# A change to a kernel

A Trainium2 kernel in raw Bass. Each change is traced through the code before it is run; then its result is given, and at the end why.

## The inputs

From the reference program:

~~~python
kernel_name = 'mk_recurrent_d1_jaxref_r4_1ce301'
~~~

The reference program's inputs, by name, type and shape:

~~~text
L0_attn_x: float32 [2, 2048, 256]
L0_attn_W_qkv: float32 [768, 256]
L0_attn_W_proj: float32 [256, 256]
L0_attn_b_proj: float32 [256]
L0_attn_ln_gamma: float32 [256]
L0_attn_ln_beta: float32 [256]
L0_attn_spatial_centers: float32 [256, 2]
L0_ffn_wqkv: float32 [2, 256, 1536]
L0_ffn_q_scale: float32 [2, 64]
L0_ffn_k_scale: float32 [2, 64]
L0_ffn_wo: float32 [2, 512, 256]
L0_ffn_ln_g: float32 [2, 256]
L0_ffn_ln_b: float32 [2, 256]
L0_ffn_w1: float32 [2, 256, 1364]
L0_ffn_b1: float32 [2, 1364]
L0_ffn_w2: float32 [2, 682, 256]
L0_ffn_b2: float32 [2, 256]
~~~

## The kernel

This version passes the check below. Parts that the changes do not touch are left out, as marked.

~~~python
from contextlib import ExitStack
import numpy as np
import concourse.bass as bass
from concourse import mybir
P = 128
F32 = mybir.dt.float32
BF16 = mybir.dt.bfloat16
ALU = mybir.AluOpType
ACT = mybir.ActivationFunctionType
AX = mybir.AxisListType
RMAX = bass.bass_isa.ReduceOp.max
BANK = 512
B, N, D = 2, 2048, 256
T = B * N
HEADS, HD = 16, 16
SCALE = float(HD) ** -0.5
PTS = 256
LN_EPS = 1e-5
CHUNK = 512
NCHUNK = T // CHUNK
JT = CHUNK // P
NMB = 2 * D // P
QC = N // CHUNK
KB = N // P
STEPS = B * QC * KB
GROUPS = B * QC
PARTS = 3
TERM_ROWS = 6 * HD
SHIFT_ROWS = 2
CT = 32
AUG = TERM_ROWS + SHIFT_ROWS
LEAD = KB + 10
MSTEP = 13
PRING = 16
SRING = 3
ST_USES = STEPS + GROUPS
PAIRS = STEPS // 2
PV_USES = KB // 4 * 2
PVH = GROUPS * PV_USES
VW = 32
LAYERS = 2
WINDOW = 128
NWIN = N // WINDOW
LH, LD = 8, 64
COLS = 64
INNER = LH * LD
PAIR = P // LD
NPAIR = LH // PAIR
HID = int(D * 4 * 2 / 3)
HB = 6
FULL = HID // P
REST = HID - FULL * P
SHARED = 2 * FULL
SHARED_ROWS = 64 + REST
PLAIN_SPOT = ((2, 0), (2, 1), (3, 0), (3, 1), (3, 2))
U_WAITS = {0: 2, 2: 3, 3: 4, 4: 6}
HIDDEN_COLS = SHARED * P + SHARED_ROWS
QK_SCALE = 8.0
NORM_MIN = 1e-12
MASKED = 1e25
ITEMS = LAYERS * B
DIST_MIN = 1e-6
BIAS_STRENGTH = 0.1
PV_PLAN = {10: (0, 0, 0), 12: (0, 0, 1), 14: (0, 4, 0), 0: (-1, 4, 1),
           2: (-1, 8, 0), 4: (-1, 8, 1), 6: (-1, 12, 0), 7: (-1, 12, 1)}
HALF = CHUNK // 2
SUMS_STEP = 7
FIRST_STEP = 9
def build(nc, x, wqkT, wvT, wpT, b_proj, gamma, beta, centers, centersT, wqkv, qk_gain, qk_gain_swapped, rotary,
          wo, ln_gain, ln_bias, w1, b1, w2, b2, out):
    xT_dram = nc.dram_tensor("xT_scratch", (2, P, T), F32, kind="Internal").ap()
    q_dram = nc.dram_tensor("q_parts", (HEADS, HD, PARTS, T), BF16, kind="Internal").ap()
    k_dram = nc.dram_tensor("k_parts", (HEADS, HD, PARTS, T), BF16, kind="Internal").ap()
    res_dram = nc.dram_tensor("res_scratch", (T, D), F32, kind="Internal").ap()
    acc_dram = nc.dram_tensor("acc_scratch", (B, HEADS, P, N), F32, kind="Internal").ap()
    with ExitStack() as top:
        def sem(name):
            return top.enter_context(nc.semaphore(name))
        banks = top.enter_context(nc.psum_tensor("banks", [P, 8, BANK], F32))
        def keep(name, shape, dt):
            return top.enter_context(nc.sbuf_tensor(name, shape, dt))
        ident = keep("ident", [P, P], F32)
        identb = keep("identb", [P, P], BF16)
        wqkv_sb = keep("wqkv_sb", [P, LAYERS, 2, 3 * INNER], F32)
        w1_sb = keep("w1_sb", [P, LAYERS, 2, HIDDEN_COLS], F32)
        w2_sb = keep("w2_sb", [P, LAYERS, HB, D], F32)
        wp_sb = keep("wp_sb", [P, 2, D], F32)
        b1_sb = keep("b1_sb", [P, LAYERS, SHARED + 1], F32)
        b2_sb = keep("b2_sb", [P, LAYERS, 2], F32)
        lng_sb = keep("lng_sb", [P, LAYERS, 2], F32)
        lnb_sb = keep("lnb_sb", [P, LAYERS, 2], F32)
        gains = keep("gains", [P, LAYERS, 4, LD], F32)
        early = ExitStack()
        def sb(name, shape, dt):
            return early.enter_context(nc.sbuf_tensor(name, shape, dt))
        wqk_sb = sb("wqk_sb", [P, 2, 2 * D], F32)
        wv_sb = sb("wv_sb", [P, 2, D], F32)
        gamma_sb = sb("gamma_sb", [P, D], F32)
        beta_sb = sb("beta_sb", [P, D], F32)
        bproj_sb = sb("bproj_sb", [P, D], F32)
        crow = sb("crow", [P, 2, PTS], F32)
        ccol = sb("ccol", [P, 3, 2], F32)
        dist = sb("dist", [P, 3, PTS], F32)
        dtmp = sb("dtmp", [P, 3, PTS], F32)
        bias_exp = sb("bias_exp", [P, 3, PTS], F32)
        dmax = sb("dmax", [P, 8], F32)
        v_all = sb("v_all", [P, T // P, D], F32)
        q_aug = sb("q_aug", [P, B, N], BF16)
        k_aug = sb("k_aug", [P, B, N], BF16)
        v_cur = sb("v_cur", [P, B, KB, VW], F32)
        pair_max = sb("pair_max", [P, 2, QC, 2], F32)
        row_max = sb("row_max", [P, QC], F32)
        shift = sb("shift", [P, QC, SHIFT_ROWS], BF16)
        phase1 = ExitStack()
        def pb(name, shape, dt):
            return phase1.enter_context(nc.sbuf_tensor(name, shape, dt))
        x_in = pb("x_in", [P, 2, JT, D], F32)
        xn = pb("xn", [P, 2, JT, D], F32)
        xn2 = pb("xn2", [P, JT, D], F32)
        xnT = pb("xnT", [P, 2, 2, CHUNK], F32)
        stats = pb("stats", [P, JT, 6], F32)
        total = pb("total", [P, JT, 2], F32)
        between = pb("between", [P, JT], F32)
        mean = pb("mean", [P, 2, JT], F32)
        variances = pb("variances", [P, 2, 2, JT], F32)
        roots = pb("roots", [P, 2, 2, JT], F32)
        rstd = pb("rstd", [P, 2, 2, JT], F32)
        ratio = pb("ratio", [P, 2, JT], F32)
        rest = pb("rest", [P, NMB, CHUNK], F32)
        parts = pb("parts", [P, NMB, PARTS, CHUNK], BF16)
        phase1.close()
        probs = sb("probs", [P, PRING, CHUNK], F32)
# ... lines 133 to 135 left out
        def fb(name, shape, dt=F32):
            return late.enter_context(nc.sbuf_tensor(name, shape, dt))
# ... lines 138 to 141 left out
        one = fb("one", [P, 1])
# ... lines 143 to 173 left out
        wo_sb = fb("wo_sb", [P, LAYERS, NPAIR, D])
        late.close()
        consts_in = sem("consts_in")
        dist_in = sem("dist_in")
        pool_const = sem("pool_const")
        minus_set = sem("minus_set")
        identb_set = sem("identb_set")
        dist_step = sem("dist_step")
        dist_sqrt = sem("dist_sqrt")
        dist_red = sem("dist_red")
        dist_scale = sem("dist_scale")
        dist_exp = sem("dist_exp")
        bias_ready = sem("bias_ready")
# ... lines 187 to 203 left out
        v_saved = sem("v_saved")
# ... lines 205 to 209 left out
        aug_loaded = [sem(f"aug_loaded{b}") for b in range(B)]
        v_copied = sem("v_copied")
        st_ready = sem("st_ready")
        smax_ready = sem("smax_ready")
        smax_read = sem("smax_read")
        max_step = sem("max_step")
        shift_ready = sem("shift_ready")
        shift_saved = sem("shift_saved")
        prob_ready = sem("prob_ready")
        bias_done = sem("bias_done")
        pv_done = sem("pv_done")
        acc_saved = sem("acc_saved")
        acc_stored = sem("acc_stored")
        phase1_end = sem("phase1_end")
# ... lines 224 to 291 left out
        def at(i, k, n=1, per=1):
            return i * (ITEMS * per) + (k * per + n)
        def parts_of(k):
            return (k // B) % LAYERS, k % B
        def lanes(b):
            return 4 * b
        def place(hh):
            return hh // 4 * 4 + hh % 2 * 2 + hh // 2 % 2
        def head_at(p):
            return p // 4 * 4 + p % 2 * 2 + p // 2 % 2
        def places(n):
            first = 0 if n == 0 else LH // 2
            return range(first, first + LH // 2)
        def is_final(k):
            return k % ITEMS >= ITEMS - B
        def final_of(i, k):
            return i * B + k % B
        def written_out():
            yield 0, 0, True
# ... lines 311 to 315 left out
        def chunks(engine):
            with engine.Fori(0, NCHUNK // 2 - 1) as it:
                for u in range(2):
                    yield it * 2 + u, it, u, True, True
            for u in range(2):
                yield NCHUNK - 2 + u, NCHUNK // 2 - 1, u, u == 0, False
        def ring(h, use):
            return (h * ST_USES + use) % SRING
        def use_of(step):
            return step + (step + KB - MSTEP - 1) // KB
        def turns():
            yield 0, range(FIRST_STEP), False
            for h in range(HEADS - 1):
                yield h, range(FIRST_STEP, FIRST_STEP + STEPS), False
            yield HEADS - 1, range(FIRST_STEP, STEPS + SUMS_STEP + 1), True
        block = top.enter_context(nc.Block())
        NCONST = 4
        AUG_LOADS = 16 * 12
        LN_STEPS = 6
        FF_WEIGHTS = 16 * 12
        @block.sync
        def _(sp):
            xv = x.rearrange("b (c j p) d -> (b c) p j d", p=P, j=JT)
            def load(c, half):
                sp.dma_start(x_in[:, half], xv[c]).then_inc(x_loaded[half], 16)
# ... lines 341 to 360 left out
            def load_aug(h, b):
                for dram, aug, first, single in ((q_dram, q_aug, 0, 0), (k_dram, k_aug, 1, 2)):
                    src = dram[bass.ds(h, 1), :, :, b * N:(b + 1) * N][0].rearrange("d s t -> s d t")
                    for row, part, n in ((0, first, 2), (2, single, 1), (3, 0, 3)):
                        for s_ in range(n):
                            sp.dma_start(aug[(row + s_) * HD:(row + s_ + 1) * HD, b, :], src[part + s_]
                                         ).then_inc(aug_loaded[b], 16)
# ... lines 368 to 405 left out
            def load_weights(group):
                if group == 0:
                    sp.dma_start(wqkv_sb[:], wqkv.rearrange("l (k p) e -> p l k e", p=P)).then_inc(ff_weights, 16)
                elif group == 2:
                    sp.dma_start(w1_sb[:], w1.rearrange("l (k p) e -> p l k e", p=P)).then_inc(ff_weights, 16)
                elif group == 4:
                    sp.dma_start(w2_sb[:], w2.rearrange("l (j p) e -> p l j e", p=P)).then_inc(ff_weights, 16)
                    sp.dma_start(wp_sb[:], wpT.rearrange("(k p) e -> p k e", p=P)).then_inc(ff_weights, 16)
                elif group == 5:
                    sp.dma_start(b1_sb[:], b1).then_inc(ff_weights, 16)
                    sp.dma_start(b2_sb[:], b2).then_inc(ff_weights, 16)
                    sp.dma_start(lng_sb[:], ln_gain).then_inc(ff_weights, 16)
                    sp.dma_start(lnb_sb[:], ln_bias).then_inc(ff_weights, 16)
                elif group == 6:
                    for k, src in ((0, qk_gain), (1, qk_gain_swapped)):
                        for l in range(LAYERS):
                            sp.dma_start(gains[:, l, k::2, :], src[l].partition_broadcast(P)
                                         ).then_inc(ff_weights, 16)
            def store_sums(h, group):
                b, qc = group // QC, group % QC
                sp.wait_ge(acc_saved, h * GROUPS + (group + 2))
                sp.dma_start(acc_dram[b, bass.ds(h, 1), :, qc * CHUNK:(qc + 1) * CHUNK][0], acc_sb[:]
                             ).then_inc(acc_stored, 16)
            def load_window(w, b):
                sp.dma_start(xT[:, 0, b, :, 1:], xT_dram[:, :, bass.ds(w * WINDOW + b * N, WINDOW)]
                             .rearrange("k p t -> p k t")).then_inc(x_window[b], 16)
            def heads():
                yield 0, 1
                with nc.sync.Fori(1, HEADS - 1) as h:
                    yield h, nc.sync.snap(h + 1)
            for h, next_head in heads():
                for group in range(GROUPS):
                    if isinstance(h, int):
                        load_weights(group)
                    if group == QC - 1:
                        sp.wait_ge(st_ready, h * ST_USES + (STEPS // 2 + GROUPS // 2 + 1))
                        load_aug(next_head, 0)
                    if group == GROUPS - 1:
                        sp.wait_ge(st_ready, h * ST_USES + (ST_USES + 1))
                        load_aug(next_head, 1)
                    store_sums(h, group)
            for group in range(GROUPS):
                store_sums(HEADS - 1, group)
                if group == QC - 1:
                    for b in range(B):
                        load_window(0, b)
                    sp.dma_start(tables[:], rotary[0]).then_inc(tables_in, 16)
            for b in range(B):
                sp.wait_ge(aug_loaded[b], AUG_LOADS * HEADS)
            sp.wait_ge(acc_stored, 16 * HEADS * GROUPS + 16)
            sp.wait_ge(phase2_end, 4)
            sp.dma_start(wo_sb[:], wo.rearrange("l (k p) e -> p l k e", p=P)).then_inc(wo_in, 16)
# ... lines 458 to 466 left out
            def load_finals(i):
                for b in range(B):
                    sp.wait_ge(result_stored[b], i * 16 + 16)
                    sp.dma_start(x_win[:, b], x[b, bass.ds(i * WINDOW, WINDOW), :]).then_inc(final_in[b], 16)
                    sp.dma_start(res_win[:, b], res_dram[bass.ds(i * WINDOW + b * N, WINDOW), :]).then_inc(final_in[b], 16)
            def store(i, b):
                sp.wait_ge(result_ready, i * B + (b + 1))
                sp.dma_start(out[b, bass.ds(i * WINDOW, WINDOW), :], s_win[:, b]).then_inc(result_stored[b], 16)
# ... lines 475 to 502 left out
        def _(pool):
            nc.gpsimd.memset(ident[:], 0.0).then_inc(pool_const, 1)
            pool.wait_ge(pool_const, 1)
            nc.gpsimd.affine_select(out=ident[:], in_=ident[:], compare_op=ALU.not_equal, fill=1.0, base=0,
                                    pattern=[[-1, P]], channel_multiplier=1).then_inc(pool_const, 1)
            nc.gpsimd.memset(v_cur[:], 0.0).then_inc(v_copied, 1)
            pool.wait_ge(v_copied, 1)
            nc.gpsimd.memset(v_cur[:, :, :, HD:VW], 1.0).then_inc(v_copied, 1)
            pool.wait_ge(v_copied, 2)
            nc.gpsimd.memset(k_aug[TERM_ROWS:AUG], -1.0).then_inc(minus_set, 1)
            pool.wait_ge(minus_set, 1)
            pool.wait_ge(consts_in, 16 * NCONST)
            nc.gpsimd.tensor_tensor(beta_sb[:], beta_sb[:], bproj_sb[:], ALU.add).then_inc(res_step, 1)
            for c, it, u, ahead, ahead2 in chunks(nc.gpsimd):
                for mb in range(NMB):
                    if mb == 1:
                        pool.wait_ge(res_step, 1)
                        pool.wait_ge(xn2_ready, c + 1)
                        nc.gpsimd.tensor_tensor(xn2[:], xn2[:], beta_sb[:].unsqueeze(1).to_broadcast([P, JT, D]),
                                                ALU.add).then_inc(res_ready, 1)
                    pool.wait_ge(part2, c * NMB + (mb + 1))
                    nc.gpsimd.tensor_tensor(parts[:, mb, 2 if mb < 2 else 0], rest[:, mb], parts[:, mb, 1],
                                            ALU.subtract).then_inc(part3, 1)
                if not ahead2 and not ahead:
                    pool.wait_ge(dist_red, 1)
                    nc.gpsimd.partition_all_reduce(dmax[:, 1:2], dmax[:, 0:1], P, RMAX).then_inc(dist_red, 1)
            pool.wait_ge(v_copied, 2)
            pool.wait_ge(v_saved, NCHUNK + 1)
            def copy_values(h, b):
                nc.gpsimd.tensor_copy(v_cur[:, b, :, 0:HD],
                                      v_all[:, b * KB:(b + 1) * KB, bass.ds(h * HD, HD)]).then_inc(v_copied, 1)
            def apply_bias(h, b):
                for kb in range(3):
                    step = b * QC * KB + kb
                    pool.wait_ge(prob_ready, h * STEPS + (step + 2))
                    rows = P if kb < 2 else 1
                    tile = probs[0:rows, step % PRING, 1:PTS + 1]
                    nc.gpsimd.tensor_tensor(tile, tile, bias_exp[0:rows, kb, :], ALU.mult).then_inc(bias_done, 1)
            def split_max(h, group):
                pool.wait_ge(smax_read, h * PAIRS + ((group + 1) * (PAIRS // GROUPS) + 2))
                pool.wait_ge(shift_saved, h * GROUPS + group)
                for q in range(QC):
                    last = nc.gpsimd.tensor_scalar(row_max[:, q:q + 1], pair_max[:, group % 2, q, 0:1],
                                                   pair_max[:, group % 2, q, 1:2], None, ALU.max)
                last.then_inc(max_step, 1)
                pool.wait_ge(max_step, h * (2 * GROUPS) + (2 * group + 1))
                nc.gpsimd.tensor_copy(shift[:, :, 0], row_max[:]).then_inc(max_step, 1)
                pool.wait_ge(max_step, h * (2 * GROUPS) + (2 * group + 2))
                nc.gpsimd.tensor_tensor(shift[:, :, 1], row_max[:], shift[:, :, 0], ALU.subtract).then_inc(shift_ready, 1)
            def serve_head(h, next_head):
                apply_bias(h, 0)
                split_max(h, 1)
                pool.wait_ge(pv_done, h * PVH + 1)
                copy_values(h, 1)
                for group in range(2, QC + 1):
                    split_max(h, group)
                apply_bias(h, 1)
                if next_head is not None:
                    pool.wait_ge(pv_done, h * PVH + (PVH // 2 + 1))
                    copy_values(next_head, 0)
                for group in range(QC + 1, GROUPS + (next_head is not None)):
                    split_max(h, group)
            copy_values(0, 0)
            pool.wait_ge(bias_ready, 1)
            for h in range(HEADS):
                serve_head(h, h + 1 if h + 1 < HEADS else None)
            pool.wait_ge(bias_done, HEADS * 6)
            nc.gpsimd.memset(xT[:, 1], 0.0).then_inc(ff_const, 1)
            nc.gpsimd.memset(xT[:, 0, :, :, 0:1], 0.0).then_inc(ff_const, 1)
            nc.gpsimd.memset(x1T[:], 0.0).then_inc(ff_const, 1)
            nc.gpsimd.memset(half_power[:], -0.5).then_inc(ff_const, 1)
            nc.gpsimd.memset(one[:], 1.0).then_inc(ff_const, 1)
            nc.gpsimd.memset(mask_prev[:], 0.0).then_inc(ff_const, 1)
            nc.gpsimd.memset(mask[:, 0:WINDOW], MASKED).then_inc(ff_const, 1)
# ... lines 577 to 583 left out
            def rotary_table(l):
                nc.gpsimd.tensor_tensor(tab[:, l], tables[:], gains[:, l], ALU.mult).then_inc(tab_ready, 1)
# ... lines 586 to 596 left out
            def move(dst, src):
                shape = src.shape
                ones = one[:]
                while len(ones.shape) < len(shape):
                    ones = ones.unsqueeze(1)
                return nc.gpsimd.tensor_tensor(dst, src, ones.to_broadcast(shape), ALU.mult)
            def invert_norms(i, k, sums, first, last):
                b = k % B
                norm = norms[:, b, first:last]
                pool.wait_ge(norm_sums, at(i, k, sums, 4))
                nc.gpsimd.tensor_tensor(norm, norm, half_power[:, 0:last - first], ALU.pow).then_inc(inv_norms, 1)
            def invert_k(i, k):
                invert_norms(i, k, 2, LH, 2 * LH)
            def invert_q(i, k, n):
                invert_norms(i, k, 4, n * (LH // 2), (n + 1) * (LH // 2))
# ... lines 612 to 618 left out
            def carry_keys(i, k):
                l, b = parts_of(k)
                pool.wait_ge(scores_done, at(i, k, 2, 2))
                move(kT[:, l, b, :, 0:WINDOW], kT[:, l, b, :, WINDOW:]).then_inc(k_carried, 1)
            def widen_sums(i, k):
                b = k % B
                pool.wait_ge(inv_rows, at(i, k))
                nc.gpsimd.tensor_tensor(oT[:, b].rearrange("p j (r d) -> p (j r) d", d=LD),
                                        row_sums[:, b].unsqueeze(2).to_broadcast([P, LH, LD]),
                                        one[:].unsqueeze(1).to_broadcast([P, LH, LD]), ALU.mult).then_inc(widened, 1)
            def invert_deviation(i, k):
                b = k % B
                pool.wait_ge(var_done, at(i, k))
                nc.gpsimd.tensor_tensor(fmv[:, b, 1:2], fmv[:, b, 1:2], half_power[:, 0:1],
                                        ALU.pow).then_inc(rstd_done, 1)
            def carry_inputs(i, k):
                l, b = parts_of(k)
                pool.wait_ge(x1_ready, at(i, k))
                move(xT[:, l, b, :, 0:1], xT[:, l, b, :, WINDOW:]).then_inc(x_carried, 1)
            def carry_values(i, k):
                l, b = parts_of(k)
                pool.wait_ge(o_done, at(i, k))
                move(vw[:, l, b, 0], vw[:, l, b, 1]).then_inc(v_carried, 1)
            def carry_hidden(i, k):
                l, b = parts_of(k)
                pool.wait_ge(h_done, at(i, k))
                move(x1T[:, l, b, :, 0:1], x1T[:, l, b, :, WINDOW:]).then_inc(x1_carried, 1)
            def next_table(i, k):
                pool.wait_ge(q_crossed, at(i, k + 1))
                pool.wait_ge(tables_in, i * 16 + (16 * (k // ITEMS) + 32))
                rotary_table(k // B % LAYERS)
# ... lines 650 to 702 left out
        def _(act):
            nc.scalar.sem_inc(v_saved, 1)
            def root(c, u):
                act.wait_ge(ln_var, c + 1)
                nc.scalar.activation(roots[:, u], variances[:, u], ACT.Sqrt).then_inc(ln_sqrt, 1)
            def keep_xT(c, u):
                act.wait_ge(xT_done, c + 1)
                nc.scalar.copy(xnT[:, u], banks[:, 0:2, :]).then_inc(xnT_ready, 1)
            def first_part(c, mb):
                act.wait_ge(parts_stored[mb], c * 16 + 16)
                act.wait_ge(qk_done, c * NMB + (mb + 1))
                nc.scalar.copy(parts[:, mb, 0 if mb < 2 else 2], banks[:, 2 + mb, :]).then_inc(part1, 1)
            def second_part(c, mb):
                act.wait_ge(rest_ready, (c + 1) * NMB + (mb + 1))
                nc.scalar.copy(parts[:, mb, 1], rest[:, mb]).then_inc(part2, 1)
            root(0, 0)
            keep_xT(0, 0)
            root(1, 1)
            for c, it, u, ahead, ahead2 in chunks(nc.scalar):
# ... lines 722 to 736 left out
                    root(c + 2, u)
                second_part(c, 3)
                act.wait_ge(v_done, c + 2)
                nc.scalar.copy(v_all[:, bass.ds(c * JT, JT), :],
                               banks[:, 6:8, :].rearrange("p a (j d) -> p (a j) d", d=D)).then_inc(v_saved, 1)
            act.wait_ge(phase1_end, 1)
            def save_shift(group, bank):
                b, qc = (group // QC) % B, group % QC
                nc.scalar.copy(q_aug[TERM_ROWS:AUG, b, qc * CHUNK:(qc + 1) * CHUNK],
                               banks[TERM_ROWS:AUG, bank, 0:CHUNK // 2].bitcast(BF16)).then_inc(shift_saved, 1)
            def save_sums(h, group):
                act.wait_ge(pv_done, h * PVH + ((group + 1) * PV_USES + 1))
                act.wait_ge(acc_stored, (h * GROUPS + group) * 16 + 16)
                nc.scalar.copy(acc_sb[:], banks[:, 3, :]).then_inc(acc_saved, 1)
            nc.scalar.sem_inc(prob_ready, 1)
            nc.scalar.sem_inc(acc_saved, 1)
            act.wait_ge(st_ready, 1)
            save_shift(0, 0)
            act.wait_ge(dist_scale, 1)
            nc.scalar.activation(bias_exp[:], dist[:], ACT.Exp, scale=dmax[:, 4:5]).then_inc(dist_exp, 1)
            for h, steps, ends in turns():
                for step in steps:
                    group, kb, use = step // KB, step % KB, use_of(step)
                    if ends and step >= STEPS:
                        if step == STEPS + SUMS_STEP:
                            save_sums(h, group - 1)
                        continue
                    act.wait_ge(st_ready, h * ST_USES + (use + 2 - (ends and step > STEPS - KB + MSTEP)))
                    act.wait_ge(pv_done, h * PVH + (1 if step < PRING else (step - PRING) // 4 * 2 + 3))
                    nc.scalar.activation(probs[:, step % PRING, :], banks[:, ring(h, use), :], ACT.Exp,
                                         scale=SCALE).then_inc(prob_ready, 1)
                    if kb == MSTEP and not (ends and group + 1 == GROUPS):
                        act.wait_ge(st_ready, h * ST_USES + (use + 3))
                        save_shift(group + 1, ring(h, use + 1))
                    if kb == SUMS_STEP and group > 0:
                        save_sums(h, group - 1)
            act.wait_ge(acc_saved, HEADS * GROUPS + 1)
            act.wait_ge(prob_ready, HEADS * STEPS + 1)
            act.wait_ge(shift_saved, HEADS * GROUPS)
            nc.scalar.sem_inc(phase2_end, 1)
            act.wait_ge(phase2_end, 4)
            act.wait_ge(ff_const, 10)
            act.wait_ge(ff_weights, FF_WEIGHTS)
            nc.scalar.sem_inc(y_kept, B)
            def square(i, k, n):
                b = k % B
                act.wait_ge(qk_ready, at(i, k, 2 - n, 2))
                if n == 0:
                    act.wait_ge(q_crossed, at(i, k))
                nc.scalar.activation(squares[:, b, n], banks[:, lanes(b) + n, :], ACT.Square).then_inc(squares_done, 1)
            def keep_v(i, k):
                l, b = parts_of(k)
                act.wait_ge(v_ready, at(i, k))
                act.wait_ge(v_carried, at(i, k))
                nc.scalar.copy(vw[:, l, b, 1], banks[:, lanes(b) + 3, :]).then_inc(v_kept, 1)
            def keep_q(i, k):
                b = k % B
                act.wait_ge(qkT_done, at(i, k))
                nc.scalar.copy(qT[:, b].rearrange("p j (r t) -> p r j t", r=2),
                               banks[:, lanes(b) + 1:lanes(b) + 3, D:2 * D]
                               .rearrange("p r (j t) -> p r j t", t=LD)).then_inc(qT_kept, 1)
# ... lines 798 to 823 left out
            def keep_spread(i, k):
                b = k % B
                act.wait_ge(spread_done, at(i, k))
                nc.scalar.copy(oT[:, b], banks[:, lanes(b) + 2, :]).then_inc(spread_kept, 1)
            def keep_normed(i, k):
                l, b = parts_of(k)
# ... lines 830 to 847 left out
            def keep_branch(i, k):
                b = k % B
                act.wait_ge(y_done, final_of(i, k) + 1)
                nc.scalar.activation(silu[:, b], banks[:, lanes(b) + 2, 0:D], ACT.Tanh, scale=0.5).then_inc(tanh_done, 1)
                nc.scalar.mul(y_tok[:, b], banks[:, lanes(b) + 2, 0:D], 0.5).then_inc(y_kept, 1)
# ... lines 853 to 878 left out
        def _(dve):
            def norm_stats(c, u):
                for j in range(JT):
                    last = nc.vector.bn_stats(stats[:, j, :], x_in[:, u, j, :])
                last.then_inc(ln_step, 1)
# ... lines 884 to 907 left out
            def residual(c, u):
                dve.wait_ge(res_stored, c * 16 + 16)
                dve.wait_ge(ln_step, c * LN_STEPS + 6)
                dve.wait_ge(xn_ready, c + 1)
                for j in range(JT):
                    last = nc.vector.scalar_tensor_tensor(xn2[:, j, :], xn[:, u, j, :], ratio[:, u, j:j + 1],
                                                          gamma_sb[:], ALU.mult, ALU.mult)
                last.then_inc(xn2_ready, 1)
            def split_rest(c, mb):
                dve.wait_ge(part1, c * NMB + (mb + 1))
                nc.vector.tensor_tensor(rest[:, mb], banks[:, 2 + mb, :], parts[:, mb, 0 if mb < 2 else 2],
                                        ALU.subtract).then_inc(rest_ready, 1)
            nc.vector.sem_inc(rest_ready, NMB)
            dve.wait_ge(pool_const, 2)
            nc.vector.tensor_copy(identb[:], ident[:]).then_inc(identb_set, 1)
            for u in range(2):
                dve.wait_ge(x_loaded[u], 16)
                norm_stats(u, u)
                norm_variance(u, u)
                norm_apply(u, u)
            dve.wait_ge(consts_in, 16 * NCONST)
            for c, it, u, ahead, ahead2 in chunks(nc.vector):
                split_rest(c, 0)
                residual(c, u)
                if not ahead:
                    dve.wait_ge(dist_step, 3)
                    nc.vector.tensor_tensor(dist[:], dist[:], dtmp[:], ALU.add).then_inc(dist_step, 2)
# ... lines 935 to 958 left out
            def max_pair(h, t):
                group, q, half = t // (PAIRS // GROUPS), (t // 2) % QC, t % 2
                if t % (PAIRS // GROUPS) == 0 and h * GROUPS + group >= 2:
                    dve.wait_ge(max_step, 2 * (h * GROUPS + group - 2) + 1)
                dve.wait_ge(smax_ready, h * PAIRS + (t + 1))
                nc.vector.tensor_reduce(pair_max[:, group % 2, q, half:half + 1],
                                        banks[:, 4 + 2 * (t % 2):6 + 2 * (t % 2), :],
                                        AX.XY, ALU.max).then_inc(smax_read, 1)
            def first_shift():
                dve.wait_ge(smax_read, PAIRS // GROUPS + 2)
                nc.vector.tensor_tensor(row_max[:], pair_max[:, 0, :, 0], pair_max[:, 0, :, 1], ALU.max
                                        ).then_inc(max_step, 1)
                dve.wait_ge(max_step, 1)
                nc.vector.tensor_copy(shift[:, :, 0], row_max[:]).then_inc(max_step, 1)
                dve.wait_ge(max_step, 2)
                nc.vector.tensor_tensor(shift[:, :, 1], row_max[:], shift[:, :, 0], ALU.subtract).then_inc(shift_ready, 1)
            nc.vector.sem_inc(smax_read, 2)
            for t in range(PAIRS // GROUPS):
                max_pair(0, t)
            first_shift()
            dve.wait_ge(dist_red, 2)
            nc.vector.tensor_scalar(dmax[:, 2:3], dmax[:, 1:2], DIST_MIN, None, ALU.max).then_inc(dist_step, 1)
            nc.vector.tensor_scalar(dmax[:, 3:4], dmax[:, 1:2], DIST_MIN, -BIAS_STRENGTH, ALU.is_gt,
                                    ALU.mult).then_inc(dist_step, 1)
            dve.wait_ge(dist_step, 7)
            nc.vector.reciprocal(dmax[:, 5:6], dmax[:, 2:3]).then_inc(dist_step, 1)
            dve.wait_ge(dist_step, 8)
            nc.vector.tensor_tensor(dmax[:, 4:5], dmax[:, 5:6], dmax[:, 3:4], ALU.mult).then_inc(dist_scale, 1)
            for t in range(PAIRS // GROUPS, LEAD // 2):
                max_pair(0, t)
            dve.wait_ge(dist_exp, 1)
            nc.vector.memset(bias_exp[0:1, 0, :], 1.0).then_inc(bias_ready, 1)
            for h, steps, ends in turns():
                for step in steps:
                    tile = step + LEAD
                    if ends and tile >= STEPS:
                        continue
                    if tile % 2 == 1:
                        max_pair(h, tile // 2)
            dve.wait_ge(smax_read, HEADS * PAIRS + 2)
            nc.vector.sem_inc(phase2_end, 1)
            dve.wait_ge(phase2_end, 4)
            dve.wait_ge(ff_const, 10)
            dve.wait_ge(ff_weights, FF_WEIGHTS)
            nc.vector.sem_inc(sum_ready, B)
            nc.vector.sem_inc(x2_ready, B)
# ... lines 1005 to 1031 left out
            def turn_k(i, k):
                b = k % B
                dve.wait_ge(k_crossed, at(i, k))
                nc.vector.tensor_tensor(turned[:, b, 1], turned[:, b, 1], crossed[:, b, 1], ALU.add).then_inc(k_added, 1)
# ... lines 1036 to 1065 left out
            def invert_rows(i, k):
                b = k % B
                dve.wait_ge(rows_added, at(i, k))
                dve.wait_ge(exp_done, at(i, k, 2, 2))
                nc.vector.reciprocal(row_sums[:, b], row_sums[:, b]).then_inc(inv_rows, 1)
# ... lines 1071 to 1119 left out
            def invert_heads(i, k):
                b = k % B
                dve.wait_ge(heads_added, final_of(i, k) + 1)
                inverse = heads_win[:, b, 1, :, 0, :]
                nc.vector.reciprocal(inverse, inverse).then_inc(heads_inv, 1)
# ... lines 1125 to 1178 left out
        def _(pe):
            pe.wait_ge(pool_const, 2)
            nc.tensor.sem_inc(v_done, 1)
            def transpose_x(c, u):
# ... lines 1183 to 1213 left out
            pe.wait_ge(v_saved, NCHUNK + 1)
            def max_tile(before, t):
                pair, b, q, kq = t // 2, (t // (QC * KB)) % B, (t // (N // BANK)) % KB, t % (N // BANK)
                if t % 2 == 0:
                    pe.wait_ge(smax_read, before + (pair + 1))
                for m in range(0, P, CT):
                    last = nc.tensor.matmul(banks[m:m + CT, 4 + t % 4, :],
                                            q_aug[0:TERM_ROWS, b, q * P + m:q * P + m + CT],
                                            k_aug[0:TERM_ROWS, b, kq * BANK:(kq + 1) * BANK], start=True, stop=True)
                if t % 2 == 1:
                    last.then_inc(smax_ready, 1)
            def bank_free(h, use):
                if h * ST_USES + use < SRING:
                    return
                if use < SRING:
                    h, use = h - 1, use + ST_USES
                group, kb = divmod(use - SRING, KB + 1)
                if kb == MSTEP + 1:
                    pe.wait_ge(shift_saved, h * GROUPS + (group + 2))
                else:
                    pe.wait_ge(prob_ready, h * STEPS + (group * KB + kb - (kb > MSTEP) + 2))
            def shift_rows(h, group, use):
                pe.wait_ge(shift_ready, h * GROUPS + (group + 1))
                bank_free(h, use)
                if h == 0 and group == 0:
                    pe.wait_ge(identb_set, 1)
                for j in range(JT):
                    last = nc.tensor.transpose(
                        banks[TERM_ROWS:AUG, ring(h, use), j * P // 2:(j + 1) * P // 2].bitcast(BF16),
                        shift[:, j, :], identb[:])
                last.then_inc(st_ready, 1)
            def scores_to_exp(h, step):
                group, kb, use = step // KB, step % KB, use_of(step)
                b, qc = (group // QC) % B, group % QC
                if kb == 0:
                    pe.wait_ge(shift_saved, h * GROUPS + (group + 1))
                bank_free(h, use)
                for m in range(0, P, CT):
                    last = nc.tensor.matmul(banks[m:m + CT, ring(h, use), :],
                                            k_aug[0:AUG, b, kb * P + m:kb * P + m + CT],
                                            q_aug[0:AUG, b, qc * CHUNK:(qc + 1) * CHUNK], start=True, stop=True)
                last.then_inc(st_ready, 1)
            def weighted(h, group, first, half):
                b = group // QC
                if first == 0 and half == 0:
                    pe.wait_ge(acc_saved, h * GROUPS + (group + 1))
                    pe.wait_ge(v_copied, h * 2 + (3 + b))
                    if group % QC == 0:
                        pe.wait_ge(bias_done, h * 6 + (b * 3 + 3))
                if half == 0:
                    pe.wait_ge(prob_ready, h * STEPS + (group * KB + first + 5))
                cols = slice(half * HALF, (half + 1) * HALF)
                for g in range(4):
                    last = nc.tensor.matmul(banks[CT * g:CT * g + VW, 3, cols], v_cur[:, b, first + g, :],
                                            probs[:, (group * KB + first + g) % PRING, cols],
                                            start=(first == 0 and half == 0), stop=(first == KB - 4),
                                            skip_group_check=True)
                last.then_inc(pv_done, 1)
            nc.tensor.sem_inc(pv_done, 1)
            pe.wait_ge(aug_loaded[0], AUG_LOADS)
            for t in range(KB):
                max_tile(0, t)
            shift_rows(0, 0, 0)
            for t in range(KB, LEAD):
                max_tile(0, t)
            pe.wait_ge(minus_set, 1)
            for h, steps, ends in turns():
                for step in steps:
                    group, kb = step // KB, step % KB
                    if not (ends and step >= STEPS):
                        scores_to_exp(h, step)
                    ago, first, half = PV_PLAN.get(kb, (-2 * GROUPS, 0, 0))
                    if group + ago >= 0:
                        weighted(h, group + ago, first, half)
                    pair = (step + LEAD) // 2
                    if step % 2 == 1 and not (ends and pair >= PAIRS):
                        if pair == PAIRS // 2:
                            pe.wait_ge(aug_loaded[1], h * AUG_LOADS + AUG_LOADS)
                        if pair == PAIRS:
                            pe.wait_ge(aug_loaded[0], h * AUG_LOADS + 2 * AUG_LOADS)
                        for t in (2 * pair, 2 * pair + 1):
                            max_tile(h * PAIRS, t)
                    if kb == MSTEP and not (ends and group + 1 >= GROUPS):
                        shift_rows(h, group + 1, use_of(step) + 1)
            pe.wait_ge(pv_done, HEADS * PVH + 1)
            nc.tensor.sem_inc(phase2_end, 1)
            pe.wait_ge(prob_ready, HEADS * STEPS + 1)
            pe.wait_ge(acc_saved, HEADS * GROUPS + 1)
            pe.wait_ge(smax_read, HEADS * PAIRS + 2)
            pe.wait_ge(ff_const, 10)
            pe.wait_ge(ff_weights, FF_WEIGHTS)
            def in_halves(out, stationary, moving, start, stop):
                cols = stationary.shape[-1]
                for first in range(0, cols, COLS):
                    size = min(COLS, cols - first)
                    last = nc.tensor.matmul(out[first:first + size], stationary[:, first:first + size], moving,
                                            start=start, stop=stop)
                return last
# ... lines 1312 to 1325 left out
            def project_v(i, k):
# ... lines 1327 to 1332 left out
                last.then_inc(v_ready, 1)
            def turn_rows(b, at_col, tile):
                for r in range(2):
                    rows = slice(r * LD, (r + 1) * LD)
# ... lines 1337 to 1497 left out
_INS = {
# ... lines 1499 to 1532 left out
def swapped(a):
    return np.concatenate([a[..., LD // 2:], a[..., :LD // 2]], axis=-1)
def by_block(a, blocks, size):
    return a.reshape(a.shape[0], blocks, size).transpose(2, 0, 1)
def hidden_columns(a):
    plain, gates = a[..., :HID], a[..., HID:]
    gap = np.zeros(a.shape[:-1] + (64 - REST,), dtype=a.dtype)
    return np.concatenate([plain[..., :FULL * P], gates[..., :FULL * P], plain[..., FULL * P:], gap,
                           gates[..., FULL * P:]], axis=-1)
def hidden_rows(a):
    columns = hidden_columns(a)
    padded = np.pad(columns, ((0, 0), (0, (SHARED + 1) * P - HIDDEN_COLS)))
    return by_block(padded, SHARED + 1, P)
def kernel(**inputs):
# ... lines 1547 to 1552 left out
    for name, lay in _INS.items():
        a = _np.ascontiguousarray(lay(inputs))
        arrays[f"in_{name}"] = a
        args.append(nc.dram_tensor(f"in_{name}", a.shape, _mybir.dt.from_np(a.dtype), kind="ExternalInput").ap())
    out = nc.dram_tensor("out_0", (B, N, D), F32, kind="ExternalOutput").ap()
# ... lines 1558 to 1561 left out
~~~

## The check

Each version is built for the chip and then run in the instruction-level simulator with its race detector on. The run must end, and the outputs must be finite and agree with the reference within bounds. A version can fail by a data race, a semaphore race, a deadlock, NaN or inf, wrong values, a read of memory that it has not written, or a refusal by the build. The simulator fills memory that was never written with NaN and refuses most reads of bytes that still belong to an earlier tile. The race detector takes semaphore waits and drains, with what follows from them, as order. Queue order serves between TensorE's matmuls and transposes, except in the row-tile case below; on another engine it does not order a compute instruction's write after an earlier compute instruction's read, whatever the distance. It also counts as data races, when nothing orders them, two engines on one PSUM bank and 32-partition quadrant, reads included; two matmuls from different row tiles of one tiling mode into one bank and quadrant; and two Pool instructions in which different Q7 cores both read or both write the same 16 partitions, the cores being counted from each operand's start partition. A wait on an engine's compute instruction covers its earlier compute instructions. Most reads of SBUF or PSUM bytes last written under another tensor's name are refused, padding included.

## Change 1, to the kernel above

~~~diff
--- before.py
+++ after.py
@@ -30,10 +30,10 @@
 CT = 32
 AUG = TERM_ROWS + SHIFT_ROWS
 LEAD = KB + 10
-MSTEP = 13
+TURN = 32
+TURNS = P // TURN
 PRING = 16
 SRING = 3
-ST_USES = STEPS + GROUPS
 PAIRS = STEPS // 2
 PV_USES = KB // 4 * 2
 PVH = GROUPS * PV_USES
@@ -80,7 +80,6 @@
         def keep(name, shape, dt):
             return top.enter_context(nc.sbuf_tensor(name, shape, dt))
         ident = keep("ident", [P, P], F32)
-        identb = keep("identb", [P, P], BF16)
         wqkv_sb = keep("wqkv_sb", [P, LAYERS, 2, 3 * INNER], F32)
         w1_sb = keep("w1_sb", [P, LAYERS, 2, HIDDEN_COLS], F32)
         w2_sb = keep("w2_sb", [P, LAYERS, HB, D], F32)
@@ -110,7 +109,8 @@
         v_cur = sb("v_cur", [P, B, KB, VW], F32)
         pair_max = sb("pair_max", [P, 2, QC, 2], F32)
         row_max = sb("row_max", [P, QC], F32)
-        shift = sb("shift", [P, QC, SHIFT_ROWS], BF16)
+        shift = sb("shift", [P, QC, TURN], BF16)
+        shift_rows = sb("shift_rows", [P, QC, TURN], BF16)
         phase1 = ExitStack()
         def pb(name, shape, dt):
             return phase1.enter_context(nc.sbuf_tensor(name, shape, dt))
@@ -177,7 +177,7 @@
         dist_in = sem("dist_in")
         pool_const = sem("pool_const")
         minus_set = sem("minus_set")
-        identb_set = sem("identb_set")
+        shift_zeroed = sem("shift_zeroed")
         dist_step = sem("dist_step")
         dist_sqrt = sem("dist_sqrt")
         dist_red = sem("dist_red")
@@ -214,6 +214,7 @@
         smax_read = sem("smax_read")
         max_step = sem("max_step")
         shift_ready = sem("shift_ready")
+        shift_turned = sem("shift_turned")
         shift_saved = sem("shift_saved")
         prob_ready = sem("prob_ready")
         bias_done = sem("bias_done")
@@ -319,10 +320,8 @@
                     yield it * 2 + u, it, u, True, True
             for u in range(2):
                 yield NCHUNK - 2 + u, NCHUNK // 2 - 1, u, u == 0, False
-        def ring(h, use):
-            return (h * ST_USES + use) % SRING
-        def use_of(step):
-            return step + (step + KB - MSTEP - 1) // KB
+        def ring(h, step):
+            return (h * STEPS + step) % SRING
         def turns():
             yield 0, range(FIRST_STEP), False
             for h in range(HEADS - 1):
@@ -438,10 +437,10 @@
                     if isinstance(h, int):
                         load_weights(group)
                     if group == QC - 1:
-                        sp.wait_ge(st_ready, h * ST_USES + (STEPS // 2 + GROUPS // 2 + 1))
+                        sp.wait_ge(st_ready, h * STEPS + STEPS // 2)
                         load_aug(next_head, 0)
                     if group == GROUPS - 1:
-                        sp.wait_ge(st_ready, h * ST_USES + (ST_USES + 1))
+                        sp.wait_ge(st_ready, h * STEPS + STEPS)
                         load_aug(next_head, 1)
                     store_sums(h, group)
             for group in range(GROUPS):
@@ -511,6 +510,8 @@
             pool.wait_ge(v_copied, 2)
             nc.gpsimd.memset(k_aug[TERM_ROWS:AUG], -1.0).then_inc(minus_set, 1)
             pool.wait_ge(minus_set, 1)
+            nc.gpsimd.memset(shift[:], 0.0).then_inc(shift_zeroed, 1)
+            pool.wait_ge(shift_zeroed, 1)
             pool.wait_ge(consts_in, 16 * NCONST)
             nc.gpsimd.tensor_tensor(beta_sb[:], beta_sb[:], bproj_sb[:], ALU.add).then_inc(res_step, 1)
             for c, it, u, ahead, ahead2 in chunks(nc.gpsimd):
@@ -539,9 +540,8 @@
                     tile = probs[0:rows, step % PRING, 1:PTS + 1]
                     nc.gpsimd.tensor_tensor(tile, tile, bias_exp[0:rows, kb, :], ALU.mult).then_inc(bias_done, 1)
             def split_max(h, group):
-                pool.wait_ge(smax_read, h * PAIRS + ((group + 1) * (PAIRS // GROUPS) + 2))
-                pool.wait_ge(shift_saved, h * GROUPS + group)
                 for q in range(QC):
+                    pool.wait_ge(smax_read, h * PAIRS + (group * (PAIRS // GROUPS) + 2 * (q + 1) + 2))
                     last = nc.gpsimd.tensor_scalar(row_max[:, q:q + 1], pair_max[:, group % 2, q, 0:1],
                                                    pair_max[:, group % 2, q, 1:2], None, ALU.max)
                 last.then_inc(max_step, 1)
@@ -549,6 +549,16 @@
                 nc.gpsimd.tensor_copy(shift[:, :, 0], row_max[:]).then_inc(max_step, 1)
                 pool.wait_ge(max_step, h * (2 * GROUPS) + (2 * group + 2))
                 nc.gpsimd.tensor_tensor(shift[:, :, 1], row_max[:], shift[:, :, 0], ALU.subtract).then_inc(shift_ready, 1)
+                save_shift(h, group)
+            def save_shift(h, group):
+                b, qc = (group // QC) % B, group % QC
+                cols = q_aug[TERM_ROWS:AUG, b, qc * CHUNK:(qc + 1) * CHUNK].rearrange("s (j g c) -> s j g c", j=JT,
+                                                                                      c=TURN)
+                pool.wait_ge(shift_turned, h * GROUPS + (group + 1))
+                for g in range(TURNS):
+                    nc.gpsimd.tensor_copy(cols[:, :, g, :], shift_rows[g * TURN:g * TURN + SHIFT_ROWS]
+                                          ).then_inc(shift_saved, 1)
+                    pool.wait_ge(shift_saved, (h * GROUPS + group) * TURNS + (g + 1))
             def serve_head(h, next_head):
                 apply_bias(h, 0)
                 split_max(h, 1)
@@ -563,10 +573,13 @@
                 for group in range(QC + 1, GROUPS + (next_head is not None)):
                     split_max(h, group)
             copy_values(0, 0)
+            pool.wait_ge(v_copied, 3)
+            save_shift(0, 0)
             pool.wait_ge(bias_ready, 1)
             for h in range(HEADS):
                 serve_head(h, h + 1 if h + 1 < HEADS else None)
             pool.wait_ge(bias_done, HEADS * 6)
+            pool.wait_ge(shift_saved, HEADS * GROUPS * TURNS)
             nc.gpsimd.memset(xT[:, 1], 0.0).then_inc(ff_const, 1)
             nc.gpsimd.memset(xT[:, 0, :, :, 0:1], 0.0).then_inc(ff_const, 1)
             nc.gpsimd.memset(x1T[:], 0.0).then_inc(ff_const, 1)
@@ -740,39 +753,29 @@
                 nc.scalar.copy(v_all[:, bass.ds(c * JT, JT), :],
                                banks[:, 6:8, :].rearrange("p a (j d) -> p (a j) d", d=D)).then_inc(v_saved, 1)
             act.wait_ge(phase1_end, 1)
-            def save_shift(group, bank):
-                b, qc = (group // QC) % B, group % QC
-                nc.scalar.copy(q_aug[TERM_ROWS:AUG, b, qc * CHUNK:(qc + 1) * CHUNK],
-                               banks[TERM_ROWS:AUG, bank, 0:CHUNK // 2].bitcast(BF16)).then_inc(shift_saved, 1)
             def save_sums(h, group):
                 act.wait_ge(pv_done, h * PVH + ((group + 1) * PV_USES + 1))
                 act.wait_ge(acc_stored, (h * GROUPS + group) * 16 + 16)
                 nc.scalar.copy(acc_sb[:], banks[:, 3, :]).then_inc(acc_saved, 1)
             nc.scalar.sem_inc(prob_ready, 1)
             nc.scalar.sem_inc(acc_saved, 1)
-            act.wait_ge(st_ready, 1)
-            save_shift(0, 0)
             act.wait_ge(dist_scale, 1)
             nc.scalar.activation(bias_exp[:], dist[:], ACT.Exp, scale=dmax[:, 4:5]).then_inc(dist_exp, 1)
             for h, steps, ends in turns():
                 for step in steps:
-                    group, kb, use = step // KB, step % KB, use_of(step)
+                    group, kb = step // KB, step % KB
                     if ends and step >= STEPS:
                         if step == STEPS + SUMS_STEP:
                             save_sums(h, group - 1)
                         continue
-                    act.wait_ge(st_ready, h * ST_USES + (use + 2 - (ends and step > STEPS - KB + MSTEP)))
+                    act.wait_ge(st_ready, h * STEPS + (step + 1))
                     act.wait_ge(pv_done, h * PVH + (1 if step < PRING else (step - PRING) // 4 * 2 + 3))
-                    nc.scalar.activation(probs[:, step % PRING, :], banks[:, ring(h, use), :], ACT.Exp,
+                    nc.scalar.activation(probs[:, step % PRING, :], banks[:, ring(h, step), :], ACT.Exp,
                                          scale=SCALE).then_inc(prob_ready, 1)
-                    if kb == MSTEP and not (ends and group + 1 == GROUPS):
-                        act.wait_ge(st_ready, h * ST_USES + (use + 3))
-                        save_shift(group + 1, ring(h, use + 1))
                     if kb == SUMS_STEP and group > 0:
                         save_sums(h, group - 1)
             act.wait_ge(acc_saved, HEADS * GROUPS + 1)
             act.wait_ge(prob_ready, HEADS * STEPS + 1)
-            act.wait_ge(shift_saved, HEADS * GROUPS)
             nc.scalar.sem_inc(phase2_end, 1)
             act.wait_ge(phase2_end, 4)
             act.wait_ge(ff_const, 10)
@@ -918,8 +921,6 @@
                 nc.vector.tensor_tensor(rest[:, mb], banks[:, 2 + mb, :], parts[:, mb, 0 if mb < 2 else 2],
                                         ALU.subtract).then_inc(rest_ready, 1)
             nc.vector.sem_inc(rest_ready, NMB)
-            dve.wait_ge(pool_const, 2)
-            nc.vector.tensor_copy(identb[:], ident[:]).then_inc(identb_set, 1)
             for u in range(2):
                 dve.wait_ge(x_loaded[u], 16)
                 norm_stats(u, u)
@@ -969,13 +970,21 @@
                 nc.vector.tensor_tensor(row_max[:], pair_max[:, 0, :, 0], pair_max[:, 0, :, 1], ALU.max
                                         ).then_inc(max_step, 1)
                 dve.wait_ge(max_step, 1)
+                dve.wait_ge(shift_zeroed, 1)
                 nc.vector.tensor_copy(shift[:, :, 0], row_max[:]).then_inc(max_step, 1)
                 dve.wait_ge(max_step, 2)
                 nc.vector.tensor_tensor(shift[:, :, 1], row_max[:], shift[:, :, 0], ALU.subtract).then_inc(shift_ready, 1)
+            def turn_shift(h, group):
+                dve.wait_ge(shift_ready, h * GROUPS + (group + 1))
+                if h * GROUPS + group > 0:
+                    dve.wait_ge(shift_saved, (h * GROUPS + group) * TURNS)
+                nc.vector.transpose(shift_rows[:].rearrange("p j c -> p (j c)"),
+                                    shift[:].rearrange("p j c -> p (j c)")).then_inc(shift_turned, 1)
             nc.vector.sem_inc(smax_read, 2)
             for t in range(PAIRS // GROUPS):
                 max_pair(0, t)
             first_shift()
+            turn_shift(0, 0)
             dve.wait_ge(dist_red, 2)
             nc.vector.tensor_scalar(dmax[:, 2:3], dmax[:, 1:2], DIST_MIN, None, ALU.max).then_inc(dist_step, 1)
             nc.vector.tensor_scalar(dmax[:, 3:4], dmax[:, 1:2], DIST_MIN, -BIAS_STRENGTH, ALU.is_gt,
@@ -991,10 +1000,12 @@
             for h, steps, ends in turns():
                 for step in steps:
                     tile = step + LEAD
-                    if ends and tile >= STEPS:
+                    if tile % 2 == 0 or ends and tile > STEPS + 1:
                         continue
-                    if tile % 2 == 1:
+                    if not (ends and tile >= STEPS):
                         max_pair(h, tile // 2)
+                    if tile // 2 % (PAIRS // GROUPS) == 0:
+                        turn_shift(h, tile // 2 // (PAIRS // GROUPS) - 1)
             dve.wait_ge(smax_read, HEADS * PAIRS + 2)
             nc.vector.sem_inc(phase2_end, 1)
             dve.wait_ge(phase2_end, 4)
@@ -1222,34 +1233,15 @@
                                             k_aug[0:TERM_ROWS, b, kq * BANK:(kq + 1) * BANK], start=True, stop=True)
                 if t % 2 == 1:
                     last.then_inc(smax_ready, 1)
-            def bank_free(h, use):
-                if h * ST_USES + use < SRING:
-                    return
-                if use < SRING:
-                    h, use = h - 1, use + ST_USES
-                group, kb = divmod(use - SRING, KB + 1)
-                if kb == MSTEP + 1:
-                    pe.wait_ge(shift_saved, h * GROUPS + (group + 2))
-                else:
-                    pe.wait_ge(prob_ready, h * STEPS + (group * KB + kb - (kb > MSTEP) + 2))
-            def shift_rows(h, group, use):
-                pe.wait_ge(shift_ready, h * GROUPS + (group + 1))
-                bank_free(h, use)
-                if h == 0 and group == 0:
-                    pe.wait_ge(identb_set, 1)
-                for j in range(JT):
-                    last = nc.tensor.transpose(
-                        banks[TERM_ROWS:AUG, ring(h, use), j * P // 2:(j + 1) * P // 2].bitcast(BF16),
-                        shift[:, j, :], identb[:])
-                last.then_inc(st_ready, 1)
             def scores_to_exp(h, step):
-                group, kb, use = step // KB, step % KB, use_of(step)
+                group, kb = step // KB, step % KB
                 b, qc = (group // QC) % B, group % QC
                 if kb == 0:
-                    pe.wait_ge(shift_saved, h * GROUPS + (group + 1))
-                bank_free(h, use)
+                    pe.wait_ge(shift_saved, (h * GROUPS + group + 1) * TURNS)
+                if h * STEPS + step >= SRING:
+                    pe.wait_ge(prob_ready, h * STEPS + (step - SRING + 2))
                 for m in range(0, P, CT):
-                    last = nc.tensor.matmul(banks[m:m + CT, ring(h, use), :],
+                    last = nc.tensor.matmul(banks[m:m + CT, ring(h, step), :],
                                             k_aug[0:AUG, b, kb * P + m:kb * P + m + CT],
                                             q_aug[0:AUG, b, qc * CHUNK:(qc + 1) * CHUNK], start=True, stop=True)
                 last.then_inc(st_ready, 1)
@@ -1271,10 +1263,7 @@
                 last.then_inc(pv_done, 1)
             nc.tensor.sem_inc(pv_done, 1)
             pe.wait_ge(aug_loaded[0], AUG_LOADS)
-            for t in range(KB):
-                max_tile(0, t)
-            shift_rows(0, 0, 0)
-            for t in range(KB, LEAD):
+            for t in range(LEAD):
                 max_tile(0, t)
             pe.wait_ge(minus_set, 1)
             for h, steps, ends in turns():
@@ -1293,8 +1282,6 @@
                             pe.wait_ge(aug_loaded[0], h * AUG_LOADS + 2 * AUG_LOADS)
                         for t in (2 * pair, 2 * pair + 1):
                             max_tile(h * PAIRS, t)
-                    if kb == MSTEP and not (ends and group + 1 >= GROUPS):
-                        shift_rows(h, group + 1, use_of(step) + 1)
             pe.wait_ge(pv_done, HEADS * PVH + 1)
             nc.tensor.sem_inc(phase2_end, 1)
             pe.wait_ge(prob_ready, HEADS * STEPS + 1)
~~~

### Trace

1. Hunks in order.
- Constants: `MSTEP`, `ST_USES` go; `TURN = 32`, `TURNS = 4` come.
- `identb` goes; `shift` grows to [128, 4, 32] bf16; new `shift_rows`, same shape.
- Semaphores: `identb_set` replaced by `shift_zeroed`; new `shift_turned`.
- `ring` counts steps; `use_of` goes.
- SP: new `st_ready` counts before `load_aug`.
- Pool: memset of `shift`; `split_max` waits on `smax_read` per q and loses its `shift_saved` wait; new `save_shift` copies `shift_rows` into `q_aug[96:98]`; first `save_shift(0, 0)`; final `shift_saved` wait.
- ACT: `save_shift` and its waits go; exp waits `st_ready >= h*STEPS + step + 1`.
- DVE: `identb` copy goes; `turn_shift` transposes `shift` into `shift_rows`.
- PE: `bank_free`, `shift_rows` go; new waits in `scores_to_exp`.

2. Numbers: STEPS 128, GROUPS 8, PAIRS 64, PAIRS//GROUPS 8, KB 16, LEAD 26. Space grows by about 500 bytes a partition and `identb` frees 256; no sum is needed. `identb` has no printed reader left; whether a left-out function uses it cannot be read here.

3. Layout. The Trainium skill, "VectorE: DVE Perf Modes", states that the VectorE transpose works on 32×32 blocks, into SBUF. So `shift_rows[32g+s, j, c] = shift[32g+c, j, s]`. Query column `j*128 + g*32 + c` of `cols` gets `shift_rows[32g+s, j, c]`, the shift part s of query row 32g+c of tile j. That matches the old layout. Columns 2..31 of `shift` are written by the memset, ordered by `shift_zeroed` before DVE's first copy, so the transpose reads nothing unwritten.

4. Score banks. `st_ready` now counts one per step; exp of step s waits s+1. PE before step s ≥ 3 waits `prob_ready >= s - 1`; with the initial increment, exp(s-3) brings it to s-1. Bank `s % 3` is free. `turns` lets steps run to 136 under h; `h*128 + step` stays a global count. SP loads batch 0 after 64 score steps, batch 1 after 128; the max tiles of those batches precede these on PE (LEAD ahead). `load_aug` writes rows 0..95 only, not 96:98.

5. Is `shift` overwritten while the transpose reads it? Pool's `split_max(g)` follows `save_shift(g-1)`, which waited `shift_turned >= g`, so transpose g-1 is done. For g = 1, `save_shift(0, 0)` gives that wait. `row_max` is rewritten after the same chain: `shift_turned` follows `shift_ready`, which covers the subtract that read `row_max`.

6. Is `shift_rows` overwritten while Pool reads it? `dve.wait_ge(shift_saved, (h*8+group)*4)` covers all four copies of the previous group. PE reads rows 96:98 after `shift_saved >= (G+1)*4`. Does a new shift overwrite columns PE still reads? Those columns were last read by global group G-8. The copy follows `smax_read` for group G, hence max tiles issued on PE long after those score matmuls; matmuls complete in order.

7. `pair_max`. DVE pair t brings `smax_read` to t+3. Column q needs pairs 8g+2q and 8g+2q+1, count 8g+2q+4; the wait is `8g + 2(q+1) + 2`, equal. Reuse of slot `group % 2` waits `max_step >= 2(G-2)+1`, the increment on the last `tensor_scalar`, which covers the earlier three.

8. DVE schedule. Prologue: pairs 0..7, `turn_shift(0,0)`, pairs 8..12. Loop, odd tile: tile//2 = 16 at tile 33 (step 7) gives `max_pair(0,16)` then `turn_shift(0,1)`. With h = 0, steps 9..136 give tile//2 = 17..81, turns for groups 2..9, where 8 and 9 are head 1's groups 0 and 1. Last head: tiles 35..129, turns at 24..64, groups 2..7; at tile 129 `max_pair` is skipped. Total 2 + 15·8 + 6 = 128 turns, and Pool makes 1 + 15·8 + 7 = 128 saves, 512 = HEADS·GROUPS·TURNS.

9. Deadlock? Turn for group G comes after pair 8(G+1), tiles 16G+16 and +17. PE issues pair p at step 2p-25 or so: `pair = (step+26)//2`, so pair 16 at step 7, before step 16 needs group 1. In general pair 8(G+1) is issued at step 16G-9, before 16G. While DVE waits `shift_ready`, Pool must reach `split_max`. `apply_bias(h,0)` needs exp steps 0..2, done by step 7. After `split_max(h,1)`, `pv_done >= h*64+1`: the previous head's last use comes at kb 7 of step h*128+7, issued by PE without needing more from Pool. `apply_bias(h,1)` after `split_max(h,4)` needs steps 64..66; group 5's pair 48 comes at step 71 and its shift is needed at 80. `pv_done >= h*64+33` needs group 3's uses, finished at step 71. Can PE stall on `smax_read` meanwhile? Pair p waits `smax_read >= p+1`, that is pair p-2; pair 50 at step 75 needs pair 48, done before DVE blocks. Pair 51 at step 77 needs pair 49, after the turn, which by then has its inputs: `weighted` group 4 at kb 10 waits `v_copied` and `bias_done`, both given earlier. For group 0, kb 10 needs `bias_done` 3, given. For next head's batch 0, `copy_values(next_head, 0)` precedes. No cycle.

10. Pool neighbours. The check counts two Pool instructions in which different cores read, or write, the same 16 partitions, cores counted from each operand's start. The copies write partitions 96:98 as core 0 and read 32g:32g+2 as core 0. Each copy is followed by a wait on itself, so later full-width instructions are ordered. Before the copies: the subtract writes `shift` on all partitions (core 6 on 96..111); it is covered through `shift_ready` → transpose → `shift_turned`, which also covers earlier Pool instructions. For `save_shift(0,0)`, `shift_ready` comes from DVE, and `pool.wait_ge(v_copied, 3)` covers `copy_values(0,0)`: 2 memsets plus 1. The `shift` memset sits between waits `minus_set` and `shift_zeroed`. After `save_shift(0,0)`, its own waits precede `apply_bias`. The per-q `tensor_scalar`s all start at partition 0, with the same cores.

11. Legality of a Pool copy from start partition 0, 32, 64 into start 96. All starts are multiples of 32, 2 partitions, bf16 to bf16 in SBUF. The skill's extended-reach table gives core 0 partitions 0-15, 32-47, 64-79 and 96-111, which holds all of these. Whether the builder accepts differing starts on a Pool `tensor_copy`, the Trainium skill does not say; this stays open.

12. Removed waits. DVE loses `pool_const >= 2`, which guarded only the `ident` read; PE keeps its own. ACT loses `st_ready >= 1`; `bias_exp` still waits `dist_scale`. ACT's final `shift_saved` wait moves to Pool, before the late memsets. Pool's writes to `q_aug` rows 96:98 are the first there. PE loses the `shift_ready` wait before bank 0's first write: the first score step waits `shift_saved >= 4`, later in the same chain, after DVE's phase-1 PSUM reads; ACT's are covered by `v_saved`. On semaphores, each count of `shift_saved`, `shift_turned` and `shift_zeroed` comes from one engine in order; `max_step` and `shift_ready` pass from DVE to Pool only after `shift_turned` 1.

13. Weighing. Counts agree at first, middle and last trips, and no printed access is unordered. The riskiest new access is Pool's partition-shifting copy into `q_aug[96:98]`, closed by `pool.wait_ge(shift_turned, ...)` before it and `pool.wait_ge(shift_saved, ...)` after each. The remaining risk is a build refusal of that copy. The forecast is a pass.

Verdict before the run: it passes the check (chance of passing: 72 in 100).

### Result

The version passed the check. It also gave the right result on a Trainium2 chip.

## Why change 1 passed

A near version failed with a data race:

~~~text
RaceCondition: Serialization hazard (Pool instruction with Q7 core 6 writing SBUF partitions 96-111 then Pool instruction with Q7 core 0 writing SBUF partitions 96-111): the earlier instruction is Pool instruction #55 and engine Pool is only synchronized with Pool instructions through #47 when the current instruction issues; two Q7 cores both reading, or both writing, the same 16 SBUF partitions at the same time can corrupt data and hang the Pool engine (seen on trn2 hardware). Make the Pool engine wait for the earlier instruction's completion before it issues the current one.
Earlier instruction:
[cut]
~~~

From that version to this one (the hunks that bear on the fault; 4 others are left out):

~~~diff
--- before.py
+++ after.py
@@ -555,7 +556,8 @@
                                                                                       c=TURN)
                 pool.wait_ge(shift_turned, h * GROUPS + (group + 1))
-                for g in range(P // TURN):
-                    last = nc.gpsimd.tensor_copy(cols[:, :, g, :], shift_rows[g * TURN:g * TURN + SHIFT_ROWS])
-                last.then_inc(shift_saved, 1)
+                for g in range(TURNS):
+                    nc.gpsimd.tensor_copy(cols[:, :, g, :], shift_rows[g * TURN:g * TURN + SHIFT_ROWS]
+                                          ).then_inc(shift_saved, 1)
+                    pool.wait_ge(shift_saved, (h * GROUPS + group) * TURNS + (g + 1))
             def serve_head(h, next_head):
                 apply_bias(h, 0)
@@ -572,4 +574,5 @@
                     split_max(h, group)
             copy_values(0, 0)
+            pool.wait_ge(v_copied, 3)
             save_shift(0, 0)
             pool.wait_ge(bias_ready, 1)
~~~

The exposed place is `save_shift`. Its `tensor_copy` writes `q_aug[TERM_ROWS:AUG]`, partitions 96 and 97. The message counts this as core 0 writing 96-111, while a full-width Pool write there is core 6. The deciding rule comes from the message and the check: different cores must not write the same 16 partitions unordered, even in different tensors. On trn2 this has been seen to corrupt data and hang the engine, as the message says; the near version was not run on a chip.

For later groups `shift_turned` follows Pool's own subtract and so covers earlier Pool work. For `save_shift(0, 0)`, `shift_ready` comes from DVE and covers none of Pool's latest instructions.

The message, as cut here, does not name the pair. The sync point #47 likely lies in the chunk loop, before `partition_all_reduce` and `copy_values(0, 0)`. #55 is then likely `copy_values(0, 0)`, or part of `partition_all_reduce`. `pool.wait_ge(v_copied, 3)`, two memsets plus one copy, covers both, and the near version lacks it.

The wait on `shift_saved` after each copy closes the mirror order, a copy followed by `split_max` or `copy_values`; `apply_bias` already follows the copies through `prob_ready`. A version without only that wait was not run. The older memset of `k_aug[TERM_ROWS:AUG]` is fenced the same way, by `v_copied` 2 and `minus_set` 1.

The trace in hindsight. Step 10 decided it, naming `pool.wait_ge(v_copied, 3)` and the wait after each copy. Step 8 is false in "tile//2 = 17..81": tile 162 is even and skipped, so the range is 17..80; the total of 128 turns stands. Step 11 leaned on the extended-reach table, which the skill calls irrelevant to ordinary elementwise ops. The result settles its doubt: the partition-shifting copy built and gave the right result on the chip. It also settles step 2's doubt about a left-out reader of `identb`. Step 12's cover of phase-1 PSUM reads rested on left-out lines. Step 13 listed `shift_turned` and `shift_saved` as the closing lines but omitted the `v_copied` wait.

To carry over. When a Pool instruction is added whose operand starts at a partition other than 0, check that Pool has waited on its full-width neighbours before and after it. Check the first trip separately, where the semaphore chain may start on another engine and cover no recent Pool instruction.
